# A change to a kernel

A Trainium2 kernel in raw Bass. Each change is traced through the code before it is run; then its result is given, and at the end why.

## The inputs

From the reference program:

~~~python
kernel_name = 'mk_vit_tower_cls_d1_tok_img1024_r4_e984e3'
~~~

The reference program's inputs, by name, type and shape:

~~~text
x: float32 [32, 3, 96, 96]
cls_tok: float32 [1, 1, 256]
L0_tok_W: float32 [256, 768]
L0_tok_b: float32 [256]
L0_tok_class_token: float32 [1, 1, 256]
L0_tok_pos_embedding: float32 [1, 37, 256]
L0_attn_wq_lat: float32 [256, 64]
L0_attn_wk_lat: float32 [256, 64]
L0_attn_wv_lat: float32 [256, 64]
L0_attn_wq_heads: float32 [64, 256]
L0_attn_wk_heads: float32 [64, 256]
L0_attn_wv_heads: float32 [64, 256]
L0_attn_w_proj: float32 [256, 256]
L0_attn_b_proj: float32 [256]
L0_ffn_Win: float32 [256, 64]
L0_ffn_bin_: float32 [64]
L0_ffn_W1: float32 [64, 16]
L0_ffn_b1: float32 [64, 16]
L0_ffn_W2: float32 [64, 16]
L0_ffn_b2: float32 [64]
L0_ffn_Wout: float32 [64, 256]
L0_ffn_bout: float32 [256]
~~~

## The kernel

This version passes the check below. Parts that the changes do not touch are left out, as marked.

~~~python
from contextlib import ExitStack
import concourse.bass as bass
from concourse import mybir
F32 = mybir.dt.float32
BF16 = mybir.dt.bfloat16
ALU = mybir.AluOpType
ACT = mybir.ActivationFunctionType
AX_X = mybir.AxisListType.X
IMAGES = 32
PATCH = 16
GRID = 6
NP = GRID * GRID
T = NP + 2
D = 256
DC = D // 128
KIN = 3 * PATCH * PATCH
KC = KIN // 128
LAT = 64
HEADS = 16
HD = D // HEADS
STRIPS = HEADS // 2
ROWS = 4
M = 64
INNER = 16
KH = INNER // 2
QB = 4
NQ = IMAGES // QB
QT = QB * T
HALF = QT // 2
S3 = 3
CH = [(0, 3), (3, 3), (6, 2)]
VW = HD + 1
EPS = 1e-5
SCALE = float(HD) ** -0.5
SMALL = {"ident": 128, "causal": T, "parity": 2, "side": 2, "block": STRIPS, "tok_bias": DC, "cls2": 2 * DC,
         "pos0": DC, "pos": DC * NP, "bproj": DC, "bout": DC, "fbin": 1, "fw1": KH, "fb1": KH, "fw2": KH, "fb2": 1}
ATT_W = {"wlat": DC * 3 * LAT, "wqk_heads": D, "wv_heads": D}
FFN_W = {"wproj": DC * D, "win": DC * 2 * M, "wout": D}
def columns(fields, name):
    names = list(fields)
    start = sum(fields[n] for n in names[:names.index(name)])
    return slice(start, start + fields[name])
def build(nc, xT, wT, small_in, att_w_in, ffn_w_in, out):
    with ExitStack() as ctx:
        def sb(name, shape, dt=F32):
            return ctx.enter_context(nc.sbuf_tensor(name, shape, dt))
        def ps(name, shape):
            return ctx.enter_context(nc.psum_tensor(name, shape, F32))
        def sem(name):
            return ctx.enter_context(nc.semaphore(name))
        w_tok = sb("w_tok", [128, DC, KC, 128])
# ... lines 52 to 54 left out
        ident = small[:, columns(SMALL, "ident")]
        causal = small[0:HALF, columns(SMALL, "causal")]
        parity = small[:, columns(SMALL, "parity")]
        side = small[:, columns(SMALL, "side")]
        block = small[0:S3 * T, columns(SMALL, "block")]
        tok_bias = small[:, columns(SMALL, "tok_bias")]
        cls2 = small[:, columns(SMALL, "cls2")].rearrange("p (c n) -> p c n", c=DC)
        pos0 = small[:, columns(SMALL, "pos0")]
# ... lines 63 to 67 left out
        fw2, fb2 = small[:, columns(SMALL, "fw2")], small[:, columns(SMALL, "fb2")]
        wlat = att_w[:, columns(ATT_W, "wlat")].rearrange("p (c n) -> p c n", c=DC)
        wqk_heads = att_w[:, columns(ATT_W, "wqk_heads")]
        wvh = att_w[0:LAT, columns(ATT_W, "wv_heads")]
        wproj = ffn_w[:, columns(FFN_W, "wproj")].rearrange("p (c n) -> p c n", c=DC)
        win = ffn_w[:, columns(FFN_W, "win")].rearrange("p (c n) -> p c n", c=DC)
        wout = ffn_w[:, columns(FFN_W, "wout")]
        ident_bf = sb("ident_bf", [HALF, HALF], BF16)
        causal_bf = sb("causal_bf", [HALF, QB * 2, T], BF16)
        posb = sb("posb", [128, DC, NP])
        minus_half = sb("minus_half", [HALF, 2])
        warm = sb("warm", [1, 1])
        x_sb = sb("x_sb", [128, KC, QB * NP])
        hT = sb("hT", [128, DC, QB, T])
        h_bias = sb("h_bias", [128, NQ, DC, QT])
        st1 = sb("st1", [HALF, 2, 6])
        mv1 = sb("mv1", [HALF, 2, 2])
        ve1 = sb("ve1", [HALF, 2])
        rstd1 = sb("rstd1", [HALF, 2])
        xn = sb("xn", [HALF, 2, D])
        xnT = sb("xnT", [128, DC, QT])
        lat_qk = sb("lat_qk", [128, QT])
        lat_v = sb("lat_v", [LAT, QB, S3, T])
        Qm = sb("Qm", [128, DC, QB, 2, T])
        Kz = sb("Kz", [128, DC, QB, 2, T])
# ... lines 93 to 95 left out
        P = sb("P", [HALF, QB, STRIPS, T])
        PT = sb("PT", [S3 * T, QB, len(CH), 2 * T])
# ... lines 98 to 110 left out
        hidw = sb("hidw", [128, KH + 1, QT])
        g = sb("g", [128, QT])
        o = sb("o", [128, DC, QT])
        bank = ps("bank", [128, 8, 512])
        scores = bank[0:HALF, 0:ROWS, 0:QB * 2 * T].rearrange("p r (n k) -> p r n k", k=T)
        hT_ps = bank[:, 4, 0:DC * QB * NP].rearrange("p (c n) -> p c n", c=DC)
        xn2T_ps = bank[:, 5, 0:DC * QT].rearrange("p (c n) -> p c n", c=DC)
        PT_ps = [bank[0:S3 * T, i, 0:2 * len(CH) * 2 * T].rearrange("p (b j n) -> p b j n", b=2, j=len(CH))
                 for i in range(2)]
        h_ps = bank[0:HALF, 2, :].rearrange("p (t d) -> p t d", t=2)
        s_ps = bank[:, 3, 0:QT]
        y_ps = [bank[0:64 + T, 4 + t, 0:STRIPS * 2 * VW].rearrange("p (s a v) -> p s a v", s=STRIPS, a=2)
                for t in range(2)]
        v_ps = [bank[0:S3 * T, 6 + i, :].rearrange("p (b d) -> p b d", b=2) for i in range(2)]
        yT_ps = [bank[:, u, 0:DC * 2 * T].rearrange("p (c t n) -> p c t n", c=DC, t=2) for u in range(2)]
        xnT_ps = bank[:, 3, 0:DC * QT].rearrange("p (c n) -> p c n", c=DC)
        q_ps = bank[:, 4, 0:DC * QT]
        k_ps = bank[:, 5, 0:DC * QT]
        o_ps = bank[:, 2, 0:DC * QT].rearrange("p (c n) -> p c n", c=DC)
        proj_ps = bank[:, 6, 0:DC * QT].rearrange("p (c n) -> p c n", c=DC)
        lqk_ps = bank[:, 7, 0:QT]
        lv_ps = bank[0:LAT, 7, QT:2 * QT].rearrange("p (b t) -> p b t", b=QB)
        h2_ps = bank[0:HALF, 5, :].rearrange("p (t d) -> p t d", t=2)
        w_tok_in, small_in_sem, att_w_sem, ffn_w_sem = (
            sem("w_tok_in"), sem("small_in_sem"), sem("att_w_sem"), sem("ffn_w_sem"))
        warm_done = sem("warm_done")
        x_in = sem("x_in")
        psum_clear, set_dve, set_pool = sem("psum_clear"), sem("set_dve"), sem("set_pool")
        hT_done, hT_kept = sem("hT_done"), sem("hT_kept")
        h_done = sem("h_done")
        st1_done, mv1_done, ve1_done, rstd1_done, xn_made = (
            sem("st1_done"), sem("mv1_done"), sem("ve1_done"), sem("rstd1_done"), sem("xn_made"))
        xnT_done, xnT_kept = sem("xnT_done"), sem("xnT_kept")
        lat_done, lat_kept = sem("lat_done"), sem("lat_kept")
        V_done, V_copied, V_kept = sem("V_done"), sem("V_copied"), sem("V_kept")
        Q_done, Q_kept = sem("Q_done"), sem("Q_kept")
        K_done, K_kept = sem("K_done"), sem("K_kept")
# ... lines 148 to 152 left out
        h_bias_made, h2_bias_made = sem("h_bias_made"), sem("h2_bias_made")
        st2_done, mv2_done, ve2_done, rstd2_done, xn2_made = (
            sem("st2_done"), sem("mv2_done"), sem("ve2_done"), sem("rstd2_done"), sem("xn2_made"))
        xn2T_done, xn2T_kept = sem("xn2T_done"), sem("xn2T_kept")
        s_done, s_kept = sem("s_done"), sem("s_kept")
        hid_made = sem("hid_made")
        hidw_made, g_made = sem("hidw_made"), sem("g_made")
        o_done, o_made, o_out = sem("o_done"), sem("o_made"), sem("o_out")
        x_v = xT.rearrange("q p n -> q p n")
        SET_DVE = 1 + DC + 2 * QB + 3
        blk = ctx.enter_context(nc.Block())
        def again(n):
            return not isinstance(n, int) or n >= 1
        def steps(eng, step):
            step(0, lambda n: 0 <= n < NQ)
            step(1, lambda n: 0 <= n < NQ)
            with eng.Fori(2, NQ - 2) as q:
                step(q, lambda n: True)
            step(NQ - 2, lambda n: 0 <= n < NQ)
            step(NQ - 1, lambda n: 0 <= n < NQ)
        @blk.sync
        def _(sp):
            sp.dma_start(x_sb[:].rearrange("p k n -> p (k n)"), x_v[0]).then_inc(x_in, 16)
            sp.dma_start(small[:], small_in).then_inc(small_in_sem, 16)
            sp.dma_start(w_tok[:, 1], wT[1]).then_inc(w_tok_in, 16)
            sp.dma_start(ffn_w[:], ffn_w_in).then_inc(ffn_w_sem, 16)
            sp.sem_inc(o_out, 16)
            def load(q):
                sp.wait_ge(hT_done, q)
                sp.dma_start(x_sb[:].rearrange("p k n -> p (k n)"),
                             x_v[bass.ds(q, 1)].rearrange("a p n -> (a p) n")).then_inc(x_in, 16)
            def store(q):
                sp.wait_ge(o_made, q + 1)
                sp.dma_start(out[bass.ds(q, 1)].rearrange("a p n -> (a p) n"),
                             o[:].rearrange("p c n -> p (c n)")).then_inc(o_out, 16)
            def step(q, have):
                if have(q + 2):
                    load(q + 2)
                if have(q - 2):
                    store(q - 2)
            load(1)
            steps(sp, step)
            store(NQ - 2)
            store(NQ - 1)
            sp.wait_ge(o_out, 16 * (NQ + 1))
        @blk.gpsimd
        def _(pool):
            pool.memset(minus_half[:], -0.5).then_inc(set_pool, 1)
            pool.memset(Vbd[:], 0.0).then_inc(set_pool, 1)
            pool.wait_ge(set_pool, 2)
            pool.wait_ge(small_in_sem, 16)
            for b in range(QB):
                pool.tensor_copy(Vbd[:, b, :, :, HD], block.unsqueeze(2).to_broadcast([S3 * T, STRIPS, 2]))\
                    .then_inc(set_pool, 1)
            def rstd(ve, r, ready, done, n):
                pool.wait_ge(ready, n + 1)
                pool.tensor_tensor(r[:], ve[:], minus_half[:], ALU.pow).then_inc(done, 1)
            def weigh_hidden(q, part):
                rows = slice(part * KH // 2, (part + 1) * KH // 2)
                pool.wait_ge(hid_made, 2 * q + part + 1)
                if again(q) and part == 0:
                    pool.wait_ge(g_made, q)
                pool.tensor_tensor(hidw[:, rows, :], hid[:, rows, :],
                                   fw2[:, rows].unsqueeze(2).to_broadcast([128, KH // 2, QT]), ALU.mult).then_inc(hidw_made, 1)
            def spread_v(q, first_quad=False):
                if not first_quad:
                    pool.wait_ge(y_done, 2 * q)
                for i in range(2):
                    pool.wait_ge(V_copied, 2 * q + i + 1)
                    for b in (2 * i, 2 * i + 1):
                        last = pool.tensor_tensor(
                            Vbd[:, b, :, :, 0:HD], Vc[:, b, :].rearrange("p (s a d) -> p s a d", s=STRIPS, a=2),
                            block.unsqueeze(2).unsqueeze(3).to_broadcast([S3 * T, STRIPS, 2, HD]), ALU.mult)
                last.then_inc(V_kept, 1)
            def add_bproj(q):
                pool.wait_ge(hT_kept, q + 1)
                pool.tensor_tensor(h_bias[:, bass.ds(q, 1), :, :].rearrange("p a c n -> p (a c) n"),
                                   hT[:].rearrange("p c b t -> p c (b t)"),
                                   bproj.unsqueeze(2).to_broadcast([128, DC, QT]), ALU.add).then_inc(h_bias_made, 1)
            def add_bout(q):
                pool.wait_ge(h2T_made, q + 1)
                pool.tensor_tensor(h2_bias[:, bass.ds(q, 1), :, :].rearrange("p a c n -> p (a c) n"), h2T[:],
                                   boutb.unsqueeze(2).to_broadcast([128, DC, QT]), ALU.add).then_inc(h2_bias_made, 1)
            def norm1(q):
                rstd(ve1, rstd1, ve1_done, rstd1_done, q)
                add_bproj(q)
            norm1(0)
            spread_v(0, first_quad=True)
            norm1(1)
            def step(q, have):
                if have(q + 2):
                    norm1(q + 2)
                if have(q - 1):
                    weigh_hidden(q - 1, 0)
                if have(q + 1):
                    spread_v(q + 1)
                rstd(ve2, rstd2, ve2_done, rstd2_done, q)
                add_bout(q)
                if have(q - 1):
                    weigh_hidden(q - 1, 1)
            steps(pool, step)
            weigh_hidden(NQ - 1, 0)
            weigh_hidden(NQ - 1, 1)
        @blk.scalar
        def _(act):
            act.dma_start(w_tok[:, 0], wT[0]).then_inc(w_tok_in, 16)
            act.dma_start(att_w[:], att_w_in).then_inc(att_w_sem, 16)
            act.wait_ge(set_pool, 1)
            act.activation(warm[:], minus_half[0:1, 0:1], ACT.Exp).then_inc(warm_done, 1)
            act.wait_ge(small_in_sem, 16)
            def keep_xnT(q):
                act.wait_ge(xnT_done, q + 1)
                act.activation(xnT[:], xnT_ps, ACT.Copy).then_inc(xnT_kept, 1)
            def keep_lat(q):
                act.wait_ge(lat_done, q + 1)
                if again(q):
                    act.wait_ge(K_done, q)
                    act.wait_ge(V_done, 2 * q)
                act.activation(lat_qk[:], lqk_ps, ACT.Copy).then_inc(lat_kept, 1)
                act.activation(lat_v[:], lv_ps.unsqueeze(2).to_broadcast([LAT, QB, S3, T]), ACT.Copy).then_inc(lat_kept, 1)
            def copy_v(q):
                if again(q):
                    act.wait_ge(V_kept, q)
                for i in range(2):
                    act.wait_ge(V_done, 2 * q + i + 1)
                    act.activation(Vc[:, 2 * i:2 * i + 2, :], v_ps[i], ACT.Copy).then_inc(V_copied, 1)
            def keep_qk(q):
                act.wait_ge(Q_done, q + 1)
                if again(q):
                    act.wait_ge(S_done, ROWS * q)
                for a in range(2):
                    act.activation(Qm[:, :, :, a, :].rearrange("p c b t -> p (c b) t"),
                                   q_ps.rearrange("p (n t) -> p n t", t=T), ACT.Copy,
                                   scale=parity[:, a:a + 1]).then_inc(Q_kept, 1)
                act.wait_ge(K_done, q + 1)
                for a in range(2):
                    act.activation(Kz[:, :, :, a, :].rearrange("p c b t -> p (c b) t"),
                                   k_ps.rearrange("p (n t) -> p n t", t=T), ACT.Copy,
                                   scale=side[:, a:a + 1]).then_inc(K_kept, 1)
            def exponentials(q):
                for r in range(ROWS):
                    act.wait_ge(sub_done, ROWS * q + r + 1)
                    Pr = P[:, :, 2 * r:2 * r + 2, :]
                    act.activation(Pr, Pr, ACT.Exp, scale=SCALE).then_inc(exp_done, 1)
            def keep_PT(q):
                if again(q):
                    act.wait_ge(y_done, 2 * q)
                for i in range(2):
                    act.wait_ge(PT_done, 2 * q + i + 1)
                    act.activation(PT[:, 2 * i:2 * i + 2, :, :], PT_ps[i], ACT.Copy).then_inc(PT_kept, 1)
            def keep_yT(q):
                act.wait_ge(yT_done, q + 1)
                for u in range(2):
                    act.activation(yT[:].rearrange("p c (t u) n -> p c t u n", u=2)[:, :, :, u, :],
                                   yT_ps[u], ACT.Copy).then_inc(yT_kept, 1)
            def keep_xn2T(q):
                act.wait_ge(xn2T_done, q + 1)
                act.activation(xn2T[:], xn2T_ps, ACT.Copy).then_inc(xn2T_kept, 1)
            def keep_s(q):
                act.wait_ge(s_done, q + 1)
                act.activation(s[:], s_ps, ACT.Identity, bias=fbin[:, 0:1]).then_inc(s_kept, 1)
            def hidden(q, part):
                if part == 0:
                    act.wait_ge(s_kept, q + 1)
                    if again(q):
                        act.wait_ge(hidw_made, 2 * q)
                for k in range(part * KH // 2, (part + 1) * KH // 2):
                    last = act.activation(hid[:, k, :], s[:], ACT.Relu, bias=fb1[:, k:k + 1], scale=fw1[:, k:k + 1])
                last.then_inc(hid_made, 1)
            keep_xnT(0)
            keep_lat(0)
            keep_qk(0)
            copy_v(0)
            keep_xnT(1)
            keep_lat(1)
            def step(q, have):
                exponentials(q)
                keep_PT(q)
                if have(q - 1):
                    keep_xn2T(q - 1)
                    keep_s(q - 1)
                    hidden(q - 1, 0)
                if have(q + 1):
                    copy_v(q + 1)
                keep_yT(q)
                if have(q + 2):
                    keep_xnT(q + 2)
                if have(q + 1):
                    keep_qk(q + 1)
                if have(q - 1):
                    hidden(q - 1, 1)
                if have(q + 2):
                    keep_lat(q + 2)
            steps(act, step)
            keep_xn2T(NQ - 1)
            keep_s(NQ - 1)
            hidden(NQ - 1, 0)
            hidden(NQ - 1, 1)
        @blk.vector
        def _(dve):
            dve.memset(bank[:, 4:6, :], 0.0).then_inc(psum_clear, 1)
            dve.memset(bank[:, 0:2, :], 0.0).then_inc(psum_clear, 1)
            dve.memset(rsum[:], 1.0).then_inc(set_dve, 1)
            dve.wait_ge(small_in_sem, 16)
            for c in range(DC):
                dve.tensor_scalar(posb[:, c, :], pos[:, c, :], tok_bias[:, c:c + 1], None, ALU.add).then_inc(set_dve, 1)
            for b in range(QB):
                dve.tensor_copy(hT[:, :, b, 0], cls2[:, :, 0]).then_inc(set_dve, 1)
                dve.tensor_tensor(hT[:, :, b, 1], cls2[:, :, 1], pos0, ALU.add).then_inc(set_dve, 1)
            dve.tensor_copy(ident_bf[:], ident[0:HALF, 0:HALF]).then_inc(set_dve, 1)
            dve.tensor_copy(causal_bf[:], causal.unsqueeze(1).to_broadcast([HALF, QB * 2, T])).then_inc(set_dve, 1)
            dve.tensor_copy(hidw[:, KH, :], fb2.to_broadcast([128, QT])).then_inc(set_dve, 1)
            dve.wait_ge(set_dve, SET_DVE)
            def keep_hT(q):
                dve.wait_ge(hT_done, q + 1)
                if again(q):
                    dve.wait_ge(h_done, q)
                    dve.wait_ge(h_bias_made, q)
                dve.tensor_tensor(hT[:, 0, :, 2:T],
                                  hT_ps[:, 0, :].rearrange("p (b n) -> p b n", b=QB),
                                  posb[:, 0, :].unsqueeze(1).to_broadcast([128, QB, NP]), ALU.add)
                dve.tensor_tensor(hT[:, 1, :, 2:T],
                                  hT_ps[:, 1, :].rearrange("p (b n) -> p b n", b=QB),
                                  posb[:, 1, :].unsqueeze(1).to_broadcast([128, QB, NP]), ALU.add).then_inc(hT_kept, 1)
            def stats(src, st, mv, ve, st_done, mv_done, ve_done, n, ready):
                dve.wait_ge(ready, n + 1)
                for t in range(2):
                    dve.bn_stats(st[:, t, :], src[:, t, :]).then_inc(st_done, 1)
                dve.wait_ge(st_done, 2 * n + 2)
                dve.nop(nofuse=True)
                for t in range(2):
                    dve.bn_aggr(mv[:, t, :], st[:, t, :]).then_inc(mv_done, 1)
                dve.wait_ge(mv_done, 2 * n + 2)
                dve.tensor_scalar(ve[:], mv[:, :, 1], EPS, None, ALU.add).then_inc(ve_done, 1)
            def normalize(src, mv, r, dst, r_done, made, n, free):
                dve.wait_ge(r_done, n + 1)
                if again(n):
                    dve.wait_ge(free, n)
                for t in range(2):
                    dve.tensor_scalar(dst[:, t, :], src[:, t, :], mv[:, t, 0:1], r[:, t:t + 1],
                                      ALU.subtract, ALU.mult).then_inc(made, 1)
            def stats1(q):
                stats(h_ps, st1, mv1, ve1, st1_done, mv1_done, ve1_done, q, h_done)
            def normalize1(q):
                normalize(h_ps, mv1, rstd1, xn, rstd1_done, xn_made, q, xnT_done)
            def stats2(q):
                stats(h2_ps, st2, mv2, ve2, st2_done, mv2_done, ve2_done, q, h2_done)
            def normalize2(q):
                normalize(h2_ps, mv2, rstd2, xn2, rstd2_done, xn2_made, q, xn2T_done)
            def softmax(q):
                if again(q):
                    dve.wait_ge(PT_done, 2 * q)
                def row_max(r):
                    dve.wait_ge(S_done, ROWS * q + r + 1)
                    dve.tensor_reduce(smax[:, r, :], scores[:, r, :, :], AX_X, ALU.max).then_inc(max_done, 1)
                def subtract(r):
                    dve.wait_ge(max_done, ROWS * q + r + 1)
                    dve.tensor_tensor(P[:, :, 2 * r:2 * r + 2, :],
                                      scores[:, r, :, :].rearrange("p (b a) k -> p b a k", b=QB),
                                      smax[:, r, :].rearrange("p (b a) -> p b a", b=QB).unsqueeze(3)
                                      .to_broadcast([HALF, QB, 2, T]), ALU.subtract).then_inc(sub_done, 1)
                row_max(0)
                for r in range(1, ROWS):
                    row_max(r)
                    subtract(r - 1)
                subtract(ROWS - 1)
            def weighted_values(q):
# ... lines 420 to 427 left out
                for t in range(2):
                    dve.wait_ge(rsum_done, 2 * q + t + 1)
                    dve.tensor_tensor(y[:, t, :].rearrange("p (s a d) -> p s a d", s=STRIPS, a=2),
                                      y_ps[t][:, :, :, 0:HD],
                                      rsum[:, t, :].rearrange("p (s a) -> p s a", a=2).unsqueeze(3)
                                      .to_broadcast([64 + T, STRIPS, 2, HD]), ALU.mult).then_inc(y_made, 1)
            def residual2(q):
                dve.wait_ge(proj_done, q + 1)
                dve.wait_ge(h_bias_made, q + 1)
                if again(q):
                    dve.wait_ge(h2_done, q)
                    dve.wait_ge(h2_bias_made, q)
                dve.tensor_tensor(h2T[:], proj_ps, h_bias[:, bass.ds(q, 1), :, :].rearrange("p a c n -> p (a c) n"),
                                  ALU.add).then_inc(h2T_made, 1)
            def sum_hidden(q):
                dve.wait_ge(hidw_made, 2 * q + 2)
                if again(q):
                    dve.wait_ge(o_done, q)
                dve.tensor_reduce(g[:], hidw[:].rearrange("p k n -> p n k"), AX_X, ALU.add).then_inc(g_made, 1)
            def result(q):
                dve.wait_ge(o_done, q + 1)
                dve.wait_ge(h2_bias_made, q + 1)
                dve.wait_ge(o_out, 16 * (q + 1))
                dve.tensor_tensor(o[:], o_ps, h2_bias[:, bass.ds(q, 1), :, :].rearrange("p a c n -> p (a c) n"),
                                  ALU.add).then_inc(o_made, 1)
            def norm1(q):
                keep_hT(q)
                stats1(q)
                normalize1(q)
            norm1(0)
            norm1(1)
            def step(q, have):
                softmax(q)
                if have(q - 1):
                    normalize2(q - 1)
                if have(q + 2):
                    keep_hT(q + 2)
                if have(q + 2):
                    stats1(q + 2)
                weighted_values(q)
                if have(q + 2):
                    normalize1(q + 2)
                if have(q - 2):
                    sum_hidden(q - 2)
                    result(q - 2)
                residual2(q)
                stats2(q)
# ... lines 475 to 477 left out
            result(NQ - 2)
            sum_hidden(NQ - 1)
            result(NQ - 1)
        @blk.tensor
        def _(pe):
            mm = pe.matmul
            pe.wait_ge(psum_clear, 1)
            pe.wait_ge(w_tok_in, 16 * 2)
            def patches(q, first=False):
                pe.wait_ge(x_in, 16 * (q + 1))
                if first and again(q):
                    pe.wait_ge(hT_kept, q)
                if not first:
                    pe.wait_ge(Q_kept, 2 * (q - 1))
                for c in range(DC):
                    for k in range(KC):
                        last = mm(hT_ps[:, c, :], w_tok[:, c, k, :], x_sb[:, k, :],
                                  start=(k == 0), stop=(k == KC - 1))
                last.then_inc(hT_done, 1)
            def token_major(q):
                pe.wait_ge(hT_kept, q + 1)
                if again(q):
                    pe.wait_ge(xn_made, 2 * q)
                for t in range(2):
                    for c in range(DC):
                        last = pe.transpose(h_ps[:, t, c * 128:(c + 1) * 128],
                                            hT[:, c, 2 * t:2 * t + 2, :].rearrange("p b t -> p (b t)"), ident[:])
                last.then_inc(h_done, 1)
            def xn_transposes(q):
                if not isinstance(q, int) or q >= 3:
                    pe.wait_ge(s_kept, q - 2)
                for t in range(2):
                    pe.wait_ge(xn_made, 2 * q + t + 1)
                    for c in range(DC):
                        last = pe.transpose(xnT_ps[:, c, t * HALF:(t + 1) * HALF], xn[:, t, c * 128:(c + 1) * 128],
                                            ident[0:HALF, 0:HALF])
                last.then_inc(xnT_done, 1)
            def latents(q):
                pe.wait_ge(xnT_kept, q + 1)
                if again(q):
                    pe.wait_ge(V_copied, 2 * q)
                for c in range(DC):
                    mm(lqk_ps, wlat[:, c, 0:2 * LAT], xnT[:, c, :], start=(c == 0), stop=(c == DC - 1))
                for c in range(DC):
                    last = mm(lv_ps.rearrange("p b t -> p (b t)"), wlat[:, c, 2 * LAT:3 * LAT], xnT[:, c, :],
                              start=(c == 0), stop=(c == DC - 1))
                last.then_inc(lat_done, 1)
            def values(q):
                pe.wait_ge(lat_kept, 2 * q + 2)
                for i in range(2):
                    for b in range(2):
                        last = mm(v_ps[i][:, b, :], lat_v[:, 2 * i + b, :, :].rearrange("p s t -> p (s t)"), wvh[:],
                                  start=True, stop=True)
                    last.then_inc(V_done, 1)
            def queries_keys(q):
                pe.wait_ge(lat_kept, 2 * q + 2)
                if again(q):
                    pe.wait_ge(y_made, 2 * q)
                for c in range(DC):
                    last = mm(q_ps[:, c * QT:(c + 1) * QT], wqk_heads[0:LAT, c * 128:(c + 1) * 128],
                              lat_qk[0:LAT, :], start=True, stop=True)
                last.then_inc(Q_done, 1)
                for c in range(DC):
                    last = mm(k_ps[:, c * QT:(c + 1) * QT], wqk_heads[LAT:128, c * 128:(c + 1) * 128],
                              lat_qk[LAT:128, :], start=True, stop=True)
                last.then_inc(K_done, 1)
            def all_scores(q):
                pe.wait_ge(Q_kept, 2 * q + 2)
                pe.wait_ge(K_kept, 2 * q + 2)
                if again(q):
                    pe.wait_ge(yT_kept, 2 * q)
                if not isinstance(q, int) or q + 1 < NQ:
                    pe.wait_ge(xnT_kept, q + 2)
                else:
                    pe.wait_ge(s_kept, q - 1)
                if not isinstance(q, int) or q >= 3:
                    pe.wait_ge(o_made, q - 2)
                for r in range(ROWS):
                    mm(scores[:, r, :, :].rearrange("p n k -> p (n k)"), ident_bf[:],
                       causal_bf[:].rearrange("p n k -> p (n k)"), start=True, stop=False, skip_group_check=True)
                for c in range(DC):
                    for b in range(QB):
                        for half in range(2):
                            r = 2 * c + half
                            rows = slice(64 * half, 64 * half + 64)
                            last = mm(scores[:, r, 2 * b:2 * b + 2, :].rearrange("p a k -> p (a k)"),
                                      Qm[rows, c, b, :, :].rearrange("p a t -> p (a t)"),
                                      Kz[rows, c, b, :, :].rearrange("p a t -> p (a t)"),
                                      start=False, stop=(b == QB - 1), skip_group_check=True)
                            if b == QB - 1:
                                last.then_inc(S_done, 1)
            def p_transposes(q):
                pe.wait_ge(exp_done, ROWS * (q + 1))
                for i in range(2):
                    for b in range(2):
                        for j, (s0, n) in enumerate(CH):
                            last = pe.transpose(PT_ps[i][0:n * T, b, j, :],
                                                P[:, 2 * i + b, s0:s0 + n, :].rearrange("p s k -> p (s k)"),
                                                ident[0:HALF, 0:HALF])
                    last.then_inc(PT_done, 1)
            def attend(q, has_h, has_xn2):
                pe.wait_ge(V_kept, q + 1)
                if has_h:
                    pe.wait_ge(hT_kept, q + 3)
                for t in range(2):
                    pe.wait_ge(PT_kept, 2 * q + t + 1)
                    if has_xn2 and t == 1:
                        pe.wait_ge(xn2T_kept, q)
                    for j, (s0, n) in enumerate(CH):
                        for a in range(2):
                            for u in range(2):
                                b = 2 * t + u
                                last = mm(y_ps[t][64 * u:64 * u + T, s0:s0 + n, a, :],
                                          PT[0:n * T, b, j, a * T:(a + 1) * T], Vbd[0:n * T, b, s0:s0 + n, a, :],
                                          start=True, stop=True)
                    last.then_inc(y_done, 1)
            def y_transposes(q):
                pe.wait_ge(y_made, 2 * q + 2)
                pe.nop(nofuse=True)
                for t in range(2):
                    for c in range(DC):
                        for u in range(2):
                            last = pe.transpose(yT_ps[u][:, c, t, :], y[64 * u:64 * u + T, t, c * 128:(c + 1) * 128],
                                                ident[64 * u:64 * u + T, 64 * u:64 * u + T])
                last.then_inc(yT_done, 1)
            def project(q, has_v):
                pe.wait_ge(yT_kept, 2 * q + 2)
                if has_v:
                    pe.wait_ge(V_copied, 2 * q + 4)
                for c in range(DC):
                    for k in range(DC):
                        last = mm(proj_ps[:, c, :], wproj[:, k, c * 128:(c + 1) * 128],
                                  yT[:, k, :, :].rearrange("p b t -> p (b t)"), start=(k == 0), stop=(k == DC - 1))
                last.then_inc(proj_done, 1)
            def h2_transposes(q, has_k):
                pe.wait_ge(h2T_made, q + 1)
                if has_k:
                    pe.wait_ge(K_kept, 2 * q + 4)
                for t in range(2):
                    for c in range(DC):
                        last = pe.transpose(h2_ps[:, t, c * 128:(c + 1) * 128], h2T[:, c, t * HALF:(t + 1) * HALF], ident[:])
                last.then_inc(h2_done, 1)
            def xn2_transposes(q):
                pe.wait_ge(xn2_made, 2 * q + 2)
                for t in range(2):
                    for c in range(DC):
                        last = pe.transpose(xn2T_ps[:, c, t * HALF:(t + 1) * HALF], xn2[:, t, c * 128:(c + 1) * 128],
                                            ident[0:HALF, 0:HALF])
                last.then_inc(xn2T_done, 1)
            def ffn_in_product(q):
                pe.wait_ge(xn2T_kept, q + 1)
                for c in range(DC):
                    last = mm(s_ps, win[:, c, :], xn2T[:, c, :], start=(c == 0), stop=(c == DC - 1))
                last.then_inc(s_done, 1)
            def ffn_out_product(q):
                pe.wait_ge(g_made, q + 1)
                for c in range(DC):
                    last = mm(o_ps[:, c, :], wout[:, c * 128:(c + 1) * 128], g[:], start=True, stop=True)
                last.then_inc(o_done, 1)
            patches(0, first=True)
            pe.wait_ge(set_dve, SET_DVE)
            token_major(0)
            patches(1, first=True)
            pe.wait_ge(psum_clear, 2)
            xn_transposes(0)
            pe.wait_ge(att_w_sem, 16)
            latents(0)
            token_major(1)
            pe.wait_ge(hT_kept, 2)
            queries_keys(0)
            values(0)
            xn_transposes(1)
            all_scores(0)
            latents(1)
            pe.wait_ge(ffn_w_sem, 16)
            def step(q, have):
                if have(q + 2):
                    patches(q + 2)
                p_transposes(q)
                if have(q - 1):
                    xn2_transposes(q - 1)
                if have(q + 2):
                    token_major(q + 2)
                attend(q, has_h=have(q + 2), has_xn2=have(q - 1))
                if have(q - 1):
                    ffn_in_product(q - 1)
                if have(q + 1):
                    values(q + 1)
                y_transposes(q)
                if have(q + 2):
                    xn_transposes(q + 2)
                if have(q + 1):
                    queries_keys(q + 1)
                if have(q - 2):
                    ffn_out_product(q - 2)
                project(q, has_v=have(q + 1))
                if have(q + 2):
                    latents(q + 2)
                h2_transposes(q, has_k=have(q + 1))
                if have(q + 1):
                    all_scores(q + 1)
# ... lines 679 to 684 left out
def kernel(**inputs):
# ... lines 686 to 689 left out
    def halves(v):
        return v.reshape(DC, 128, -1).transpose(1, 0, 2)
# ... lines 692 to 694 left out
    def pack(fields, parts):
        box = np.zeros((128, sum(fields.values())), np.float32)
        for name in fields:
            v = parts[name].reshape(parts[name].shape[0], -1)
            box[:v.shape[0], columns(fields, name)] = v
        return box
    def inner(v):
        return v.reshape(M, 2, KH).transpose(1, 0, 2).reshape(128, KH)
# ... lines 703 to 740 left out
    for name, v in arrays.items():
        v = np.ascontiguousarray(v)
        feed["in_" + name] = v
        aps.append(nc.dram_tensor("in_" + name, v.shape, F32, kind="ExternalInput").ap())
    out = nc.dram_tensor("out", (NQ, 128, DC * QT), F32, kind="ExternalOutput").ap()
# ... lines 746 to 750 left out
~~~

## The check

Each version is built for the chip and then run in the instruction-level simulator with its race detector on. The run must end, and the outputs must be finite and agree with the reference within bounds. A version can fail by a data race, a semaphore race, a deadlock, NaN or inf, wrong values, a read of memory that it has not written, or a refusal by the build. The simulator fills memory that was never written with NaN and refuses most reads of bytes that still belong to an earlier tile.

## Change 1, to the kernel above

~~~diff
--- before.py
+++ after.py
@@ -26,6 +26,7 @@
 QB = 4
 NQ = IMAGES // QB
 QT = QB * T
+WARM = 11
 HALF = QT // 2
 S3 = 3
 CH = [(0, 3), (3, 3), (6, 2)]
@@ -77,7 +78,9 @@
         posb = sb("posb", [128, DC, NP])
         minus_half = sb("minus_half", [HALF, 2])
         warm = sb("warm", [1, 1])
+        warm_in = sb("warm_in", [128, 512], BF16)
         x_sb = sb("x_sb", [128, KC, QB * NP])
+        x1_sb = sb("x1_sb", [128, KC, QB * NP])
         hT = sb("hT", [128, DC, QB, T])
         h_bias = sb("h_bias", [128, NQ, DC, QT])
         st1 = sb("st1", [HALF, 2, 6])
@@ -118,6 +121,8 @@
         PT_ps = [bank[0:S3 * T, i, 0:2 * len(CH) * 2 * T].rearrange("p (b j n) -> p b j n", b=2, j=len(CH))
                  for i in range(2)]
         h_ps = bank[0:HALF, 2, :].rearrange("p (t d) -> p t d", t=2)
+        hT1_ps = bank[:, 5, 0:DC * QB * NP].rearrange("p (c n) -> p c n", c=DC)
+        h1_ps = bank[0:HALF, 1, :].rearrange("p (t d) -> p t d", t=2)
         s_ps = bank[:, 3, 0:QT]
         y_ps = [bank[0:64 + T, 4 + t, 0:STRIPS * 2 * VW].rearrange("p (s a v) -> p s a v", s=STRIPS, a=2)
                 for t in range(2)]
@@ -131,10 +136,10 @@
         lqk_ps = bank[:, 7, 0:QT]
         lv_ps = bank[0:LAT, 7, QT:2 * QT].rearrange("p (b t) -> p b t", b=QB)
         h2_ps = bank[0:HALF, 5, :].rearrange("p (t d) -> p t d", t=2)
-        w_tok_in, small_in_sem, att_w_sem, ffn_w_sem = (
-            sem("w_tok_in"), sem("small_in_sem"), sem("att_w_sem"), sem("ffn_w_sem"))
-        warm_done = sem("warm_done")
-        x_in = sem("x_in")
+        w_tok_in = [sem("w_tok0_in"), sem("w_tok1_in")]
+        small_in_sem, att_w_sem, ffn_w_sem = sem("small_in_sem"), sem("att_w_sem"), sem("ffn_w_sem")
+        warm_set, warm_done = sem("warm_set"), sem("warm_done")
+        x_in, x1_in = sem("x_in"), sem("x1_in")
         psum_clear, set_dve, set_pool = sem("psum_clear"), sem("set_dve"), sem("set_pool")
         hT_done, hT_kept = sem("hT_done"), sem("hT_kept")
         h_done = sem("h_done")
@@ -159,7 +164,8 @@
         hidw_made, g_made = sem("hidw_made"), sem("g_made")
         o_done, o_made, o_out = sem("o_done"), sem("o_made"), sem("o_out")
         x_v = xT.rearrange("q p n -> q p n")
-        SET_DVE = 1 + DC + 2 * QB + 3
+        SET_H = 1 + DC + 2
+        SET_DVE = SET_H + 3
         blk = ctx.enter_context(nc.Block())
         def again(n):
             return not isinstance(n, int) or n >= 1
@@ -174,11 +180,11 @@
         def _(sp):
             sp.dma_start(x_sb[:].rearrange("p k n -> p (k n)"), x_v[0]).then_inc(x_in, 16)
             sp.dma_start(small[:], small_in).then_inc(small_in_sem, 16)
-            sp.dma_start(w_tok[:, 1], wT[1]).then_inc(w_tok_in, 16)
+            sp.dma_start(x1_sb[:].rearrange("p k n -> p (k n)"), x_v[1]).then_inc(x1_in, 16)
             sp.dma_start(ffn_w[:], ffn_w_in).then_inc(ffn_w_sem, 16)
             sp.sem_inc(o_out, 16)
             def load(q):
-                sp.wait_ge(hT_done, q)
+                sp.wait_ge(hT_done, 2 * q)
                 sp.dma_start(x_sb[:].rearrange("p k n -> p (k n)"),
                              x_v[bass.ds(q, 1)].rearrange("a p n -> (a p) n")).then_inc(x_in, 16)
             def store(q):
@@ -190,7 +196,6 @@
                     load(q + 2)
                 if have(q - 2):
                     store(q - 2)
-            load(1)
             steps(sp, step)
             store(NQ - 2)
             store(NQ - 1)
@@ -225,7 +230,7 @@
                             block.unsqueeze(2).unsqueeze(3).to_broadcast([S3 * T, STRIPS, 2, HD]), ALU.mult)
                 last.then_inc(V_kept, 1)
             def add_bproj(q):
-                pool.wait_ge(hT_kept, q + 1)
+                pool.wait_ge(hT_kept, 2 * q + 2)
                 pool.tensor_tensor(h_bias[:, bass.ds(q, 1), :, :].rearrange("p a c n -> p (a c) n"),
                                    hT[:].rearrange("p c b t -> p c (b t)"),
                                    bproj.unsqueeze(2).to_broadcast([128, DC, QT]), ALU.add).then_inc(h_bias_made, 1)
@@ -233,15 +238,16 @@
                 pool.wait_ge(h2T_made, q + 1)
                 pool.tensor_tensor(h2_bias[:, bass.ds(q, 1), :, :].rearrange("p a c n -> p (a c) n"), h2T[:],
                                    boutb.unsqueeze(2).to_broadcast([128, DC, QT]), ALU.add).then_inc(h2_bias_made, 1)
-            def norm1(q):
+            def rstd1_of(q):
                 rstd(ve1, rstd1, ve1_done, rstd1_done, q)
+            for q in range(2):
                 add_bproj(q)
-            norm1(0)
+                rstd1_of(q)
             spread_v(0, first_quad=True)
-            norm1(1)
             def step(q, have):
                 if have(q + 2):
-                    norm1(q + 2)
+                    rstd1_of(q + 2)
+                    add_bproj(q + 2)
                 if have(q - 1):
                     weigh_hidden(q - 1, 0)
                 if have(q + 1):
@@ -255,7 +261,8 @@
             weigh_hidden(NQ - 1, 1)
         @blk.scalar
         def _(act):
-            act.dma_start(w_tok[:, 0], wT[0]).then_inc(w_tok_in, 16)
+            for c in range(DC):
+                act.dma_start(w_tok[:, c], wT[c]).then_inc(w_tok_in[c], 16)
             act.dma_start(att_w[:], att_w_in).then_inc(att_w_sem, 16)
             act.wait_ge(set_pool, 1)
             act.activation(warm[:], minus_half[0:1, 0:1], ACT.Exp).then_inc(warm_done, 1)
@@ -276,7 +283,7 @@
                 for i in range(2):
                     act.wait_ge(V_done, 2 * q + i + 1)
                     act.activation(Vc[:, 2 * i:2 * i + 2, :], v_ps[i], ACT.Copy).then_inc(V_copied, 1)
-            def keep_qk(q):
+            def keep_q(q):
                 act.wait_ge(Q_done, q + 1)
                 if again(q):
                     act.wait_ge(S_done, ROWS * q)
@@ -284,6 +291,7 @@
                     act.activation(Qm[:, :, :, a, :].rearrange("p c b t -> p (c b) t"),
                                    q_ps.rearrange("p (n t) -> p n t", t=T), ACT.Copy,
                                    scale=parity[:, a:a + 1]).then_inc(Q_kept, 1)
+            def keep_k(q):
                 act.wait_ge(K_done, q + 1)
                 for a in range(2):
                     act.activation(Kz[:, :, :, a, :].rearrange("p c b t -> p (c b) t"),
@@ -321,9 +329,9 @@
                 last.then_inc(hid_made, 1)
             keep_xnT(0)
             keep_lat(0)
-            keep_qk(0)
+            keep_q(0)
+            keep_xnT(1)
             copy_v(0)
-            keep_xnT(1)
             keep_lat(1)
             def step(q, have):
                 exponentials(q)
@@ -338,7 +346,8 @@
                 if have(q + 2):
                     keep_xnT(q + 2)
                 if have(q + 1):
-                    keep_qk(q + 1)
+                    keep_q(q + 1)
+                    keep_k(q + 1)
                 if have(q - 1):
                     hidden(q - 1, 1)
                 if have(q + 2):
@@ -350,30 +359,24 @@
             hidden(NQ - 1, 1)
         @blk.vector
         def _(dve):
-            dve.memset(bank[:, 4:6, :], 0.0).then_inc(psum_clear, 1)
+            dve.memset(warm_in[:], 0.0).then_inc(warm_set, 1)
             dve.memset(bank[:, 0:2, :], 0.0).then_inc(psum_clear, 1)
             dve.memset(rsum[:], 1.0).then_inc(set_dve, 1)
             dve.wait_ge(small_in_sem, 16)
             for c in range(DC):
                 dve.tensor_scalar(posb[:, c, :], pos[:, c, :], tok_bias[:, c:c + 1], None, ALU.add).then_inc(set_dve, 1)
-            for b in range(QB):
-                dve.tensor_copy(hT[:, :, b, 0], cls2[:, :, 0]).then_inc(set_dve, 1)
-                dve.tensor_tensor(hT[:, :, b, 1], cls2[:, :, 1], pos0, ALU.add).then_inc(set_dve, 1)
-            dve.tensor_copy(ident_bf[:], ident[0:HALF, 0:HALF]).then_inc(set_dve, 1)
-            dve.tensor_copy(causal_bf[:], causal.unsqueeze(1).to_broadcast([HALF, QB * 2, T])).then_inc(set_dve, 1)
-            dve.tensor_copy(hidw[:, KH, :], fb2.to_broadcast([128, QT])).then_inc(set_dve, 1)
-            dve.wait_ge(set_dve, SET_DVE)
-            def keep_hT(q):
-                dve.wait_ge(hT_done, q + 1)
+            dve.tensor_copy(hT[:, :, :, 0], cls2[:, :, 0].unsqueeze(2).to_broadcast([128, DC, QB])).then_inc(set_dve, 1)
+            dve.tensor_tensor(hT[:, :, :, 1], cls2[:, :, 1].unsqueeze(2).to_broadcast([128, DC, QB]),
+                              pos0.unsqueeze(2).to_broadcast([128, DC, QB]), ALU.add).then_inc(set_dve, 1)
+            dve.wait_ge(set_dve, SET_H)
+            def keep_hT(q, src=hT_ps):
+                dve.wait_ge(hT_done, 2 * q + 2)
                 if again(q):
                     dve.wait_ge(h_done, q)
                     dve.wait_ge(h_bias_made, q)
-                dve.tensor_tensor(hT[:, 0, :, 2:T],
-                                  hT_ps[:, 0, :].rearrange("p (b n) -> p b n", b=QB),
-                                  posb[:, 0, :].unsqueeze(1).to_broadcast([128, QB, NP]), ALU.add)
-                dve.tensor_tensor(hT[:, 1, :, 2:T],
-                                  hT_ps[:, 1, :].rearrange("p (b n) -> p b n", b=QB),
-                                  posb[:, 1, :].unsqueeze(1).to_broadcast([128, QB, NP]), ALU.add).then_inc(hT_kept, 1)
+                for c in range(DC):
+                    dve.tensor_tensor(hT[:, c, :, 2:T], src[:, c, :].rearrange("p (b n) -> p b n", b=QB),
+                                      posb[:, c, :].unsqueeze(1).to_broadcast([128, QB, NP]), ALU.add).then_inc(hT_kept, 1)
             def stats(src, st, mv, ve, st_done, mv_done, ve_done, n, ready):
                 dve.wait_ge(ready, n + 1)
                 for t in range(2):
@@ -391,10 +394,10 @@
                 for t in range(2):
                     dve.tensor_scalar(dst[:, t, :], src[:, t, :], mv[:, t, 0:1], r[:, t:t + 1],
                                       ALU.subtract, ALU.mult).then_inc(made, 1)
-            def stats1(q):
-                stats(h_ps, st1, mv1, ve1, st1_done, mv1_done, ve1_done, q, h_done)
-            def normalize1(q):
-                normalize(h_ps, mv1, rstd1, xn, rstd1_done, xn_made, q, xnT_done)
+            def stats1(q, src=h_ps):
+                stats(src, st1, mv1, ve1, st1_done, mv1_done, ve1_done, q, h_done)
+            def normalize1(q, src=h_ps):
+                normalize(src, mv1, rstd1, xn, rstd1_done, xn_made, q, xnT_done)
             def stats2(q):
                 stats(h2_ps, st2, mv2, ve2, st2_done, mv2_done, ve2_done, q, h2_done)
             def normalize2(q):
@@ -450,12 +453,20 @@
                 dve.wait_ge(o_out, 16 * (q + 1))
                 dve.tensor_tensor(o[:], o_ps, h2_bias[:, bass.ds(q, 1), :, :].rearrange("p a c n -> p (a c) n"),
                                   ALU.add).then_inc(o_made, 1)
-            def norm1(q):
-                keep_hT(q)
-                stats1(q)
-                normalize1(q)
-            norm1(0)
-            norm1(1)
+            keep_hT(0)
+            dve.tensor_copy(ident_bf[:], ident[0:HALF, 0:HALF]).then_inc(set_dve, 1)
+            dve.tensor_copy(causal_bf[:], causal.unsqueeze(1).to_broadcast([HALF, QB * 2, T])).then_inc(set_dve, 1)
+            dve.tensor_copy(hidw[:, KH, :], fb2.to_broadcast([128, QT])).then_inc(set_dve, 1)
+            stats1(0)
+            keep_hT(1, hT1_ps)
+            normalize1(0)
+            stats1(1, h1_ps)
+            normalize1(1, h1_ps)
+            dve.wait_ge(K_done, 1)
+            for a in range(2):
+                dve.tensor_scalar(Kz[:, :, :, a, :].rearrange("p c b t -> p (c b) t"),
+                                  k_ps.rearrange("p (n t) -> p n t", t=T), side[:, a:a + 1], None,
+                                  ALU.mult).then_inc(K_kept, 1)
             def step(q, have):
                 softmax(q)
                 if have(q - 1):
@@ -481,26 +492,20 @@
         @blk.tensor
         def _(pe):
             mm = pe.matmul
-            pe.wait_ge(psum_clear, 1)
-            pe.wait_ge(w_tok_in, 16 * 2)
-            def patches(q, first=False):
-                pe.wait_ge(x_in, 16 * (q + 1))
-                if first and again(q):
-                    pe.wait_ge(hT_kept, q)
-                if not first:
-                    pe.wait_ge(Q_kept, 2 * (q - 1))
-                for c in range(DC):
-                    for k in range(KC):
-                        last = mm(hT_ps[:, c, :], w_tok[:, c, k, :], x_sb[:, k, :],
-                                  start=(k == 0), stop=(k == KC - 1))
+            pe.wait_ge(warm_set, 1)
+            for _ in range(WARM):
+                mm(bank[:, 7, :], warm_in[:, 0:128], warm_in[:], start=True, stop=True)
+            def patches(q, c, src=x_sb, dst=hT_ps):
+                for k in range(KC):
+                    last = mm(dst[:, c, :], w_tok[:, c, k, :], src[:, k, :], start=(k == 0), stop=(k == KC - 1))
                 last.then_inc(hT_done, 1)
-            def token_major(q):
-                pe.wait_ge(hT_kept, q + 1)
-                if again(q):
+            def token_major(q, dst=h_ps):
+                pe.wait_ge(hT_kept, 2 * q + 2)
+                if not isinstance(q, int) or q >= 2:
                     pe.wait_ge(xn_made, 2 * q)
                 for t in range(2):
                     for c in range(DC):
-                        last = pe.transpose(h_ps[:, t, c * 128:(c + 1) * 128],
+                        last = pe.transpose(dst[:, t, c * 128:(c + 1) * 128],
                                             hT[:, c, 2 * t:2 * t + 2, :].rearrange("p b t -> p (b t)"), ident[:])
                 last.then_inc(h_done, 1)
             def xn_transposes(q):
@@ -522,13 +527,12 @@
                     last = mm(lv_ps.rearrange("p b t -> p (b t)"), wlat[:, c, 2 * LAT:3 * LAT], xnT[:, c, :],
                               start=(c == 0), stop=(c == DC - 1))
                 last.then_inc(lat_done, 1)
-            def values(q):
+            def values(q, i):
                 pe.wait_ge(lat_kept, 2 * q + 2)
-                for i in range(2):
-                    for b in range(2):
-                        last = mm(v_ps[i][:, b, :], lat_v[:, 2 * i + b, :, :].rearrange("p s t -> p (s t)"), wvh[:],
-                                  start=True, stop=True)
-                    last.then_inc(V_done, 1)
+                for b in range(2):
+                    last = mm(v_ps[i][:, b, :], lat_v[:, 2 * i + b, :, :].rearrange("p s t -> p (s t)"), wvh[:],
+                              start=True, stop=True)
+                last.then_inc(V_done, 1)
             def queries_keys(q):
                 pe.wait_ge(lat_kept, 2 * q + 2)
                 if again(q):
@@ -578,7 +582,7 @@
             def attend(q, has_h, has_xn2):
                 pe.wait_ge(V_kept, q + 1)
                 if has_h:
-                    pe.wait_ge(hT_kept, q + 3)
+                    pe.wait_ge(hT_kept, 2 * q + 6)
                 for t in range(2):
                     pe.wait_ge(PT_kept, 2 * q + t + 1)
                     if has_xn2 and t == 1:
@@ -634,25 +638,33 @@
                 for c in range(DC):
                     last = mm(o_ps[:, c, :], wout[:, c * 128:(c + 1) * 128], g[:], start=True, stop=True)
                 last.then_inc(o_done, 1)
-            patches(0, first=True)
-            pe.wait_ge(set_dve, SET_DVE)
+            pe.wait_ge(x_in, 16)
+            for c in range(DC):
+                pe.wait_ge(w_tok_in[c], 16)
+                patches(0, c)
+            pe.wait_ge(x1_in, 16)
+            patches(1, 0, x1_sb, hT1_ps)
             token_major(0)
-            patches(1, first=True)
-            pe.wait_ge(psum_clear, 2)
+            patches(1, 1, x1_sb, hT1_ps)
+            pe.wait_ge(psum_clear, 1)
+            token_major(1, h1_ps)
             xn_transposes(0)
             pe.wait_ge(att_w_sem, 16)
             latents(0)
-            token_major(1)
-            pe.wait_ge(hT_kept, 2)
             queries_keys(0)
-            values(0)
+            values(0, 0)
             xn_transposes(1)
+            pe.wait_ge(set_dve, SET_DVE)
             all_scores(0)
+            values(0, 1)
             latents(1)
             pe.wait_ge(ffn_w_sem, 16)
             def step(q, have):
                 if have(q + 2):
-                    patches(q + 2)
+                    pe.wait_ge(x_in, 16 * (q + 2))
+                    pe.wait_ge(Q_kept, 2 * (q + 1))
+                    for c in range(DC):
+                        patches(q + 2, c)
                 p_transposes(q)
                 if have(q - 1):
                     xn2_transposes(q - 1)
@@ -662,7 +674,8 @@
                 if have(q - 1):
                     ffn_in_product(q - 1)
                 if have(q + 1):
-                    values(q + 1)
+                    for i in range(2):
+                        values(q + 1, i)
                 y_transposes(q)
                 if have(q + 2):
                     xn_transposes(q + 2)
~~~

### Trace

1. Hunks in order.
 - `WARM = 11`, with new SBUF `warm_in` (1 KiB per partition) and `x1_sb` (6·144·4 = 3456 B).
 - PSUM views `hT1_ps` (bank 5) and `h1_ps` (bank 1).
 - Semaphores: `w_tok_in` becomes a list; `warm_set` and `x1_in` are new.
 - `SET_H` = 5 and `SET_DVE` = 8.
 - SP: quad 1 goes to `x1_sb`, and `load` waits `2 * q`.
 - Pool: `hT_kept` counts doubled, and `add_bproj` precedes rstd in the prologue.
 - ACT: both `w_tok` loads, `keep_qk` split, prologue order changed, quad 0 `keep_k` gone.
 - DVE: bank 4:6 memset gone, cls columns by broadcast, `hT_kept` incremented twice per quad, prologue interleaved, `Kz` for quad 0 built here.
 - PE: warm matmuls, `patches` per c, `values` per i, new prologue.

2. Setup counts. `set_dve` receives rsum 1, posb 2, hT columns 2, so 5 = `SET_H`; then `ident_bf`, `causal_bf` and the `hidw` row give 8 = `SET_DVE`. DVE waits 5 before the last three are issued, so no other increment can meet that wait. PE used to wait `SET_DVE` before `token_major(0)`. Does it now see the cls columns? It waits `hT_kept` 2, and DVE raised that only after its own wait on 5. `ident` also arrives through DVE's `small_in_sem` wait. PE waits 8 before `all_scores(0)`, the first use of `ident_bf` and `causal_bf`. `sum_hidden(0)` reads the `hidw` bias row after `hidw_made`, a chain through ACT and PE that starts after PE's wait on 8. Covered.

3. Shapes. `hT[:, :, :, 0]` is [128, 2, 4], and `cls2[:, :, 0].unsqueeze(2)` broadcasts to the same; `pos0` likewise. The new `Kz` write takes `k_ps` as (8, 38) from PSUM with one [128,1] fp32 scalar from `small`. The Trainium skill's PSUM page permits VectorE one PSUM tensor input and says pointer scalars do not count. All operands start at partition 0, so the quadrant warning of the VectorE page does not arise.

4. Input loads. x_in: quad 0 gives 16; `load(2)` brings it to 32 after `hT_done` 4; `load(3)` to 48 after `hT_done` 6. PE in step q waits `16 * (q + 2)`: 32, 48, and at q = 5 112, which is quad 0 plus loads 2..7, seven transfers. `x_sb` is overwritten by `load(2)` after `patches(0)` and `patches(1)` finish, by `load(3)` after both c of `patches(2)`. One transfer at a time is in flight on `x_in`. `x1_sb` is written once and read after `x1_in` 16. Each `w_tok` half has its own semaphore.

5. Warm matmuls write bank 7, all 512 columns, from `warm_in`, memset before `warm_set`. The next writer of bank 7 is `latents(0)` with start=True on the same PE queue, where matmuls complete in program order. Nobody reads the warm product.

6. The removed memset of banks 4 and 5: does anything read unwritten PSUM? `y_ps` spans partitions 0..101, while attend writes 0..37 and 64..101. Partitions 38..63, columns 0..271, must hold something. Bank 4 holds `hT_ps` on 128 partitions, columns 0..287; bank 5 holds `k_ps`, columns 0..303, and `hT1_ps` before. Both are finite and cover 272 columns, and the same products overwrote the zeros before the change. Part of `weighted_values` is left out; on printed evidence the bytes it can see there are written. Banks 0 and 1 are still memset, which serves partitions 76..113 of `PT_ps` chunk 2.

7. Prologue order on DVE: `keep_hT(0)` (hT_done 2), `stats1(0)` (h_done 1), `keep_hT(1)` (hT_done 4, h_done 1, h_bias_made 1), `normalize1(0)` (rstd1_done 1), `stats1(1)` (h_done 2), `normalize1(1)` (rstd1_done 2, xnT_done 1), `K_done` 1. PE: patches(0), patches(1,0), `token_major(0)`, patches(1,1), `token_major(1)` (hT_kept 4), `xn_transposes(0)`. Pool: `add_bproj(0)`, rstd 0, `add_bproj(1)` (hT_kept 4), rstd 1.
 Is there a circle? patches(1,1) needs only `token_major(0)`, which needs hT_kept 2. `keep_hT(1)` then runs, PE reaches `token_major(1)`, and `normalize1(0)` feeds `xn_transposes(0)`, giving xnT_done 1 for `normalize1(1)`. Pool never waits on something behind it. No circle.

8. Reuse in that stretch. `hT` is overwritten by `keep_hT(1)` after h_done 1 and h_bias_made 1, so both readers are finished. `ve1` is rewritten by `stats1(1)` after rstd1_done 1 was seen. `mv1` is rewritten by `bn_aggr` after the `st1_done` 4 wait, behind `normalize1(0)` on the strict FIFO. `rstd1` for quad 1 needs ve1_done 2, raised behind `normalize1(0)`. `xn` waits xnT_done 1.

9. Banks. The PSUM page makes two engines on one bank and quadrant an error, so each new view is checked. Bank 5: patches(1,*) end before hT_done 4; DVE reads; `k_ps` is written after lat_kept 2, which descends from xn_made 2, behind `keep_hT(1)`. Bank 1: memset precedes psum_clear 1, which PE waits before `token_major(1, h1_ps)`; scores of quad 0 enter banks 0..3 after `xn_transposes(1)` waited xn_made 4, so both h views are read out, and xnT_kept 2 clears bank 3. Bank 2 is next written by those scores. `token_major(2)` waits xn_made 4 and follows `p_transposes(0)`, which waited exp_done 4.

10. The moved K copy. PE finishes `k_ps`, DVE reads bank 5 and raises K_kept to 2, `all_scores(0)` waits 2. Could ACT's `keep_k(1)` increments meet that wait? They need K_done 2, issued by PE in step 0 after `all_scores(0)`. ACT's write of `Kz` follows `keep_q(1)`'s wait on S_done 4, so it is ordered after the reads and after DVE's write. Bank 5's next writer, `attend(0)`, follows K_kept 2.

11. `values(0, 1)` sits behind `all_scores(0)`. ACT order: `keep_q(0)`, `keep_xnT(1)`, `copy_v(0)`, `keep_lat(1)`. `all_scores(0)` needs Q_kept 2 and xnT_kept 2, both ahead of `copy_v(0)` on ACT; K_kept is from DVE. Then V_done 2, V_copied 2, `latents(1)`, lat_done 2, `keep_lat(1)`. Had `keep_xnT(1)` stayed behind `copy_v(0)`, ACT and PE would block each other; it was moved forward. `values(0, 1)` overwrites bank 7 after lat_kept 2. `keep_xnT(1)` overwrites `xnT` after xnT_done 2, raised behind `latents(0)`.

12. Steady counts. `keep_hT(q)` leaves hT_kept at 2q+2; `attend` needs quad q+2, so 2q+6, as written. At q = 5 that is 16 = 2·8. `Q_kept` 2(q+1) equals the old `2 * ((q+2) - 1)`. `values` for q+1 still raises V_done twice. The left-out tail lines are not judged.

13. Space grows by 4480 B per partition, small beside the visible buffers. Nothing found fails. The riskiest access is DVE's `Kz` write from bank 5, closed by `pe.wait_ge(K_kept, 2 * q + 2)` before the scores and by ACT's S_done wait after them. The forecast is a pass.

Verdict before the run: it passes the check (chance of passing: 91 in 100).

### Result

The version passed the check.

## Why change 1 passed

A near version failed with a data race:

~~~text
PsumBankConflict: PSUM bank conflict (core 0): DVE READ(bank) and the earlier PE WRITE(bank) both use PSUM bank 4, partitions 0-31, and nothing orders them: the earlier instruction is PE instruction #23 and engine DVE is only synchronized with PE instructions through #17.
Prior Instruction I-989 :  PE Matmult out=[dt.float32@bank_set+2192:[[4096, 128], [1, 144]]] in=[dt.float32@x_sb_set+720:[[864, 128], [1, 144]], dt.float32@w_tok_set+1408:[[1536, 128], [1, 128]]] start_tensor_calc=False stop_tensor_calc=True tile_size=(128, 128) tile_position=(0, 0)  update:S[hT_done]++1
[cut]
~~~

From that version to this one (the hunks that bear on the fault; 4 others are left out):

~~~diff
--- before.py
+++ after.py
@@ -371,9 +371,9 @@
             dve.wait_ge(set_dve, SET_H)
             def keep_hT(q, src=hT_ps):
-                for c in range(DC):
-                    dve.wait_ge(hT_done, 2 * q + c + 1)
-                    if again(q) and c == 0:
-                        dve.wait_ge(h_done, q)
-                        dve.wait_ge(h_bias_made, q)
+                dve.wait_ge(hT_done, 2 * q + 2)
+                if again(q):
+                    dve.wait_ge(h_done, q)
+                    dve.wait_ge(h_bias_made, q)
+                for c in range(DC):
                     dve.tensor_tensor(hT[:, c, :, 2:T], src[:, c, :].rearrange("p (b n) -> p b n", b=QB),
                                       posb[:, c, :].unsqueeze(1).to_broadcast([128, QB, NP]), ALU.add).then_inc(hT_kept, 1)
~~~

`keep_hT(0)` is where it could most easily have broken. `patches(0, c)` now raises `hT_done` once per c, and both halves of `hT_ps` lie in bank 4. `dve.wait_ge(hT_done, 2 * q + 2)`, placed before the loop over c, holds DVE until both halves are written.

The near version waited inside the loop, `dve.wait_ge(hT_done, 2 * q + c + 1)`. DVE could then read half 0 after a count of 1, while PE could still be writing half 1.

The message fits this. `bank_set+2192` is 4·512 + 144, the c = 1 half. `w_tok_set+1408` is 768 + 5·128, the last k of c = 1. With 11 warm matmuls and 6 per half, #17 ends c = 0 and #23 ends c = 1, and DVE was synchronized only through #17.

The columns differ, but the bank does not. The rule is in the message and in the Trainium skill's PSUM page: two engines on one bank and quadrant collide even at different addresses, so order must be by bank.

For quad 1, the same wait requires `hT_done` 4 before bank 5 is read, so `patches(1, 1)` is also finished.

On a chip. No chip run of this version is shown, and a pass in the simulator leaves that open.

The trace in hindsight. The forecast was right. Step 7 records the deciding count, `keep_hT(0)` at hT_done 2. Step 9 applies the bank rule to bank 5, where patches(1,*) end before hT_done 4, but never states it for bank 4, the bank in the near version's message. The access ranked riskiest was the `Kz` write, not the `hT_ps` read. The result settles, for the simulator, the bank reuse of step 9 and the prologue order of steps 7 and 11. Step 6 rests partly on the left-out lines of `weighted_values`, as it says; the pass shows that no NaN or unwritten read was reported there.

To carry over. When a change splits a PSUM product's completion into several increments, check that a reader on another engine waits for every part in the same bank and quadrant, not just for the columns it reads.
